# A change to a kernel

A Trainium2 kernel in raw Bass. Each change is traced through the code before it is run; then its result is given, and at the end why.

## The inputs

From the reference program:

~~~python
kernel_name = 'mk_prb_d2_jaxref_r2_f0c7f4'
~~~

The reference program's inputs, by name, type and shape:

~~~text
L0_attn_x: float32 [2, 4096, 512]
L0_attn_w1_w: float32 [512, 512]
L0_attn_w1_b: float32 [512]
L0_attn_v1_w: float32 [512, 512]
L0_attn_v1_b: float32 [512]
L0_attn_w2_w: float32 [512, 512]
L0_attn_w2_b: float32 [512]
L0_attn_conv_w: float32 [512, 1, 3]
L0_attn_A: float32 [512, 16]
L0_attn_B_ssm: float32 [512, 16]
L0_attn_C_ssm: float32 [512, 16]
L0_attn_D_ssm: float32 [512]
L0_ffn_weight: float32 [512, 512]
L0_ffn_bias: float32 [512]
L1_attn_Wq: float32 [512, 512]
L1_attn_bq: float32 [512]
L1_attn_Wk: float32 [512, 512]
L1_attn_bk: float32 [512]
L1_attn_Wv: float32 [512, 512]
L1_attn_bv: float32 [512]
L1_attn_gamma: float32 [512]
L1_attn_beta: float32 [512]
L1_ffn_W_r: float32 [512, 512]
L1_ffn_W_k: float32 [512, 512]
L1_ffn_W_v: float32 [512, 512]
L1_ffn_mu_r: float32 [512]
L1_ffn_mu_k: float32 [512]
~~~

## The kernel

This version passes the check below. Parts that the changes do not touch are left out, as marked.

~~~python
import concourse.bass as bass
from concourse import mybir
P = 128
F32 = mybir.dt.float32
F32R = mybir.dt.float32r
U32 = mybir.dt.uint32
ALU = mybir.AluOpType
ACT = mybir.ActivationFunctionType
AX = mybir.AxisListType
LN_EPS = 1e-5
QBLOCK = 32
FP6_MAX = 7.5
SCALE_EPS = 1e-30
EXPONENT_BITS = 0x7F800000
ROUND_MAGIC = 1.5 * 2.0 ** 20
# ... lines 16 to 18 left out
CHUNK = 16
OCTET = 8
# ... lines 21 to 25 left out
        self.B, self.S, self.D = 2, 4096, 512
        self.KT = self.D // P
        self.T = self.B * self.S
# ... lines 29 to 42 left out
    def tile(self, name, shape, dt=F32):
        size = 4
        for n in shape[1:]:
            size *= n
        step = 256 if size >= 1024 else 32
        at = (self.at + step - 1) // step * step
        self.at = at + size
        assert self.at <= self.end, (name, self.at, self.end)
        self.begin[name] = at
        return self.nc.alloc_sbuf_tensor_at(name, shape, dt, offset=at)
# ... lines 53 to 66 left out
def wait_reuse(eng, sem, n, lag, per=1):
# ... lines 68 to 76 left out
def phase_project(nc, sh, ins, scr, keep, banks, mem):
    KT, D, GT, GN, NG, NGB, NS = sh.KT, sh.D, sh.GT, sh.GN, sh.NG, sh.NGB, sh.NS
    NO, NCB, B = sh.NO, sh.NCB, sh.B
    sb = mem.tile
    RING, TURNED_GROUPS = 6, 2
    def sem(name):
        return nc.alloc_semaphore(name)
# ... lines 84 to 88 left out
    ring = sb("b_ring", [P, KT, RING, NCB])
# ... lines 90 to 103 left out
    rows = sb("b_rows", [P, 2, GN])
# ... lines 105 to 118 left out
    z_done = sem("b_z_done")
# ... lines 120 to 125 left out
    XB, VB, KB = banks[2:4], banks[4:6], banks[6:8]
    TB = banks[0:2] + banks[6:8]
    ident, mask8, bits = keep["ident"], keep["mask8"], keep["bits"]
# ... lines 129 to 164 left out
        for kt in parts:
# ... lines 166 to 243 left out
    def gpsimd(pool):
# ... lines 245 to 270 left out
        for kt in range(2):
            pool.wait_ge(w_hi, kt + 1)
            nc.gpsimd.tensor_tensor(w1[:, 1, kt, :], w1_raw[:, kt, :], w1[:, 0, kt, :].bitcast(F32),
                                    ALU.subtract).then_inc(w1_lo[0], 1)
# ... lines 275 to 281 left out
    def vector(dve):
        def statistics(g):
            if g == 2:
                dve.wait_ge(x2_in, 32)
            elif g:
                dve.wait_ge(x_in, 32 * (g if g < 2 else g - 1))
            for t in range(GT):
                if g == 0:
                    dve.wait_ge(x_head[t], 16)
                ins_ = nc.vector.bn_stats(stats[:, t, :], x_stat(g)[:, t, :])
            ins_.then_inc(stat, 1)
            dve.wait_ge(stat, 4 * g + 1)
            nc.vector.memset(keep["beat"][:, :], 0.0)
            for t in range(GT):
                ins_ = nc.vector.bn_aggr(moments[:, t, :], stats[:, t, :])
            ins_.then_inc(stat, 1)
            dve.wait_ge(stat, 4 * g + 2)
            nc.vector.tensor_scalar(var_eps[:, :], moments[:, :, 1], LN_EPS, None, ALU.add).then_inc(stat, 1)
# ... lines 300 to 303 left out
        def normalise_tokens(g):
            tile = x_stat(g)
            for t in range(GT):
                nc.vector.tensor_scalar(tile[:, t, :], tile[:, t, :], moments[:, t, 0:1], rstd[:, t:t + 1],
                                        ALU.subtract, ALU.mult).then_inc(xn_done, 1)
        def normalise(g):
            dve.wait_ge(xc_in, 16 * (g - 1))
            dve.wait_ge(rows_in, 16 * (g - 1))
            for kt in range(KT):
                nc.vector.tensor_tensor(channels(g, kt), channels(g, kt), row(0), ALU.subtract).then_inc(xn_done, 1)
            for kt in range(KT):
                dve.wait_ge(xn_done, 2 * KT * (g - 1) + kt + 1)
                nc.vector.tensor_tensor(channels(g, kt), channels(g, kt), row(1), ALU.mult).then_inc(xn_done, 1)
        def low_part(g, kt):
            dve.wait_ge(hi_done, KT * g + kt + 1)
            nc.vector.tensor_tensor(xt[g % 2][:, 1, kt, :], normalised(g, kt), xt[g % 2][:, 0, kt, :].bitcast(F32),
                                    ALU.subtract).then_inc(lo_done, 1)
        def weight_low(tile, raw):
            for kt in range(KT):
                dve.wait_ge(w_hi, KT + kt + 1)
                nc.vector.tensor_tensor(tile[:, 1, kt, :], raw[:, kt, :],
                                        tile[:, 0, kt, :].bitcast(F32), ALU.subtract).then_inc(w_lo, 1)
        def side_terms(c, kt):
# ... lines 327 to 330 left out
            if q < NGB:
                nc.vector.scalar_tensor_tensor(z[:, kt, ::-1, :], x1_pair(b, q - 1, kt), before, z[:, kt, ::-1, :],
                                               ALU.mult, ALU.add).then_inc(left_done, 1)
                dve.wait_ge(left_done, n)
                nc.vector.scalar_tensor_tensor(z[:, kt, ::-1, :], x1_pair(b, q, kt), behind, z[:, kt, ::-1, :],
                                               ALU.mult, ALU.add).then_inc(right_done, 1)
                return
            nc.vector.scalar_tensor_tensor(z[:, kt, 0, :], x1_row(b, 14, kt), before, z[:, kt, 0, :],
                                           ALU.mult, ALU.add)
            nc.vector.scalar_tensor_tensor(z[:, kt, 1, 1:], x1_row(b, 15, kt)[:, 0:NCB - 1], before,
                                           z[:, kt, 1, 1:], ALU.mult, ALU.add).then_inc(left_done, 1)
            dve.wait_ge(left_done, n)
            nc.vector.scalar_tensor_tensor(z[:, kt, 0, 0:NCB - 1], x1_row(b, 0, kt)[:, 1:], behind,
                                           z[:, kt, 0, 0:NCB - 1], ALU.mult, ALU.add)
            nc.vector.scalar_tensor_tensor(z[:, kt, 1, :], x1_row(b, 1, kt), behind, z[:, kt, 1, :],
                                           ALU.mult, ALU.add).then_inc(right_done, 1)
        def state_rates(half):
            columns = slice(half * NO * NS // 2, (half + 1) * NO * NS // 2)
            if half == 0:
                dve.wait_ge(exp_done, 2)
                nc.vector.tensor_scalar(a_cr[:, :], a_cr[:, :], 1.0, None, ALU.add).then_inc(a_step, 1)
                dve.wait_ge(a_step, 1)
            nc.vector.reciprocal(a_cr[:, columns], a_cr[:, columns]).then_inc(a_step, 1)
            if half == 0:
                return
            nc.vector.tensor_scalar(a_cs[:, 0, :], a_cs[:, 0, :], 1.0, None, ALU.add).then_inc(a_step, 1)
            dve.wait_ge(a_step, 4)
            nc.vector.reciprocal(a_cs[:, 0, :], a_cs[:, 0, :]).then_inc(a_step, 1)
            nc.vector.tensor_tensor(out_pow[:, :, 0], abc[:, 1, :], abc[:, 2, :], ALU.mult).then_inc(a_step, 1)
        def state_powers(doublings):
            for j in doublings:
                n = 1 << j
                dve.wait_ge(a_step, 6 + 2 * j)
                nc.vector.tensor_tensor(a_cs[:, j + 1, :], a_cs[:, j, :], a_cs[:, j, :], ALU.mult).then_inc(a_step, 1)
                nc.vector.tensor_tensor(out_pow[:, :, n:2 * n], out_pow[:, :, 0:n],
                                        a_cs[:, j, :].unsqueeze(2).broadcast_to([P, NO, n]), ALU.mult)\
# ... lines 367 to 370 left out
            nc.vector.tensor_tensor(out_pow[:, :, CHUNK], out_pow[:, :, 0], a_cs[:, 4, :], ALU.mult).then_inc(a_step, 1)
            nc.vector.tensor_copy(keep["decay"][:, :], a_cs[:, 4, :]).then_inc(a_step, 1)
        def kernel_rows():
# ... lines 374 to 380 left out
            nc.vector.tensor_tensor(kpad[:, :, CHUNK - 1], kpad[:, :, CHUNK - 1], d_rows[:, :], ALU.add)\
              .then_inc(k_step, 1)
        def body(g):
# ... lines 384 to 389 left out
            elif g + 1 < NG:
# ... lines 391 to 408 left out
        for kt in (2, 3):
            dve.wait_ge(w_hi, kt + 1)
            nc.vector.tensor_tensor(w1[:, 1, kt, :], w1_raw[:, kt, :], w1[:, 0, kt, :].bitcast(F32),
                                    ALU.subtract).then_inc(w1_lo[1], 1)
        for kt in range(KT):
# ... lines 414 to 417 left out
    def scalar(act):
        def high_part(g, kt):
# ... lines 420 to 423 left out
            nc.scalar.activation(xt[g % 2][:, 0, kt, :], normalised(g, kt), ACT.Copy).then_inc(hi_done, 1)
        def weight_high(i, tile, raw):
            act.wait_ge(w_in[i], 16)
            for kt in range(KT):
                nc.scalar.activation(tile[:, 0, kt, :], raw[:, kt, :], ACT.Copy).then_inc(w_hi, 1)
        def middle(c, kt):
# ... lines 430 to 439 left out
            if q < NGB and q != 1 and (2 * q - 3) % RING != RING - 1:
                s = (2 * q - 3) % RING
                ins_ = nc.scalar.activation(z[:, kt, ::-1, :], ring[:, kt, s:s + 2, :], ACT.Copy, scale=tap)
            else:
                for i, r in pairs:
                    ins_ = nc.scalar.activation(z[:, kt, i, :], x1_row(b, r, kt), ACT.Copy, scale=tap)
            ins_.then_inc(mid_done, 1)
# ... lines 447 to 481 left out
        tokens = scr["x"][0].rearrange("(u i m) d -> i u m d", u=2, m=CHUNK)
        for t in range(2, GT):
            act.dma_start(xc[0][:, t, :], tokens[:, t // 2, t % 2, :]).then_inc(x_head[t], 16)
        act.dma_start(keep["consts"][:, :], ins["consts"]).then_inc(const_in, 16)
        act.dma_start(keep["cols"][:, :], ins["cols"]).then_inc(const_in, 16)
        weight_high(0, w1, w1_raw)
        act.dma_start(a_cr[:, :], ins["a_rows"]).then_inc(tab_in, 16)
        act.dma_start(abc[:, :, :], ins["abc"]).then_inc(tab_in, 16)
        act.dma_start(d_rows[:, :], ins["d_rows"]).then_inc(tab_in, 16)
        act.dma_start(keep["bv_row"][:, :], ins["L1_attn_bv"].rearrange("(o d) -> o d", o=1)).then_inc(tab_in, 16)
        act.wait_ge(const_in, 32)
        for kt in range(KT):
# ... lines 494 to 500 left out
    def tensor(pe):
        def turn_x(g, kt):
# ... lines 503 to 506 left out
            for t in range(GT):
                at = t % 2 * 2 + t // 2
                mm = pe.transpose(TB[kt][:, at * P:(at + 1) * P], x_stat(g)[:, t, kt * P:(kt + 1) * P], ident[:, :])
            mm.then_inc(t_full, 1)
        def body(g):
            x = xt[g % 2]
            for m in range(KT):
                if KT * g + m >= 2:
                    pe.wait_ge(x1_done, KT * g + m - 1)
                for kt in range(KT):
# ... lines 517 to 520 left out
                    mm = split_products(pe, XB[m % 2][:, :], [w1[:, j, kt, m * P:(m + 1) * P] for j in range(2)],
                                        [x[:, j, kt, :] for j in range(2)], kt == 0, kt == KT - 1)
                mm.then_inc(x1_full, 1)
            for m in range(KT):
                if KT * g + m >= 2:
                    pe.wait_ge(v_done, KT * g + m - 1)
                for kt in range(KT):
                    if g == 0 and m == 0:
                        pe.wait_ge(w_lo, kt + 1)
                    mm = split_products(pe, VB[m % 2][:, :], [v1[:, j, kt, m * P:(m + 1) * P] for j in range(2)],
                                        [x[:, j, kt, :] for j in range(2)], kt == 0, kt == KT - 1)
                mm.then_inc(v_full, 1)
# ... lines 533 to 553 left out
        for kt in range(KT):
# ... lines 555 to 558 left out
def phase_scan(nc, sh, ins, scr, keep, banks, areas, late, mix):
    KT, D, NO, NCB, NCH, NS, B = sh.KT, sh.D, sh.NO, sh.NCB, sh.NCH, sh.NS, sh.B
    Z, Y, TABS = 6, 4, 3
    turned_x, first_weight, tokens = [areas[n] for n in ("turned_x", "first_weight", "tokens")]
    project = keep["project"]
    def sem(name):
        return nc.alloc_semaphore(name)
    zo = [tokens.tile(f"c_z{i}", [P, NCH]) for i in range(3)]
    state = [tokens.tile(f"c_state{i}", [P, B, NCB]) for i in range(2)]
    into = [tokens.tile(f"c_into{i}", [P, OCTET, NS]) for i in range(TABS)]
    toep = [tokens.tile(f"c_toep{i}", [P, OCTET, CHUNK]) for i in range(TABS)]
    outof = [tokens.tile(f"c_outof{i}", [P, OCTET, CHUNK]) for i in range(TABS)]
# ... lines 571 to 582 stand in the diff
    tab_done = sem("c_tab_done")
    own_full, state_done = sem("c_own_full"), sem("c_state_done")
    y_full, y_done = sem("c_y_full"), sem("c_y_done")
    raw_in = [sem(f"c_raw_in{i}") for i in range(2)]
# ... lines 587 to 599 stand in the diff
    MIX_FINISH_AT = {50: 0, 57: 1, NO - 1: 2}
    keep["scan"] = {
        "y": [(y_stored[i], 16 * NO // Y) for i in range(Y)],
        "y_front": [(y_stored[i], 16 * NO * (KT - 1) // KT // Y) for i in range(Y)],
        "weights": (w_lo, 4 * KT), "y_taken": y_done,
    }
    def load_z(o):
        nc.sync.dma_start(zo[o % Z][:, :], z_of[o]).then_inc(z_in[o % Z], 16)
# ... lines 608 to 628 left out
    def gpsimd(pool):
# ... lines 630 to 632 left out
        blocks = mask8.unsqueeze(2).broadcast_to([P, OCTET, CHUNK])
        for o in range(NO):
# ... lines 635 to 637 left out
            for tile, rows in ((into[i], into_t[:, o, :]), (toep[i], toep_t[:, o, :]),
                               (outof[i], out_pow[:, o, 1:CHUNK + 1])):
                nc.gpsimd.tensor_tensor(tile[:, :, :], rows.unsqueeze(1).broadcast_to([P, OCTET, CHUNK]), blocks,
                                        ALU.mult).then_inc(tab_done, 1)
# ... lines 642 to 649 left out
    def vector(dve):
        def scan(o):
            dve.wait_ge(own_full, o + 1)
            if o >= 2:
                dve.wait_ge(y_full, o - 1)
            rate = keep["decay"][:, o:o + 1].broadcast_to([P, NCB - 1])
            for b in range(B):
                nc.vector.tensor_tensor_scan(state[o % 2][:, b, 1:], rate, SB[o % 2][:, b * NCB:(b + 1) * NCB - 1],
                                             0.0, ALU.mult, ALU.add).then_inc(state_done, 1)
        def weight_low(i, kt, tile, raw):
# ... lines 660 to 692 stand in the diff
        dve.wait_ge(zeroed, 2)
        scan(0)
# ... lines 695 to 706 stand in the diff
                weight_low(i, kt, *((w2, w2_raw), (wk, wk_raw))[i])
            if o == MIX_IN_AT:
                mix["shift"]()
            if MIX_PREPARE_AT <= o < MIX_PREPARE_AT + 3 * mix["steps"]:
                mix["prepare_step"](*divmod(o - MIX_PREPARE_AT, mix["steps"]))
            if o - 2 in MIX_TURN_AT:
                mix["low_q"](MIX_TURN_AT[o - 2])
            if o == MIX_HEAD_AT:
                mix["gate_front"](0)
    def scalar(act):
        def take(o):
# ... lines 718 to 720 left out
            nc.scalar.activation(yo[o % Y][:, :], YB[o % 2][:, :], ACT.Copy).then_inc(y_done, 1)
# ... lines 722 to 724 left out
        def weight_high(i, kt, tile, raw):
            if kt == 0:
                act.wait_ge(raw_in[i], 16 * KT)
            nc.scalar.activation(tile[:, 0, kt, :], raw[:, kt, :], ACT.Copy).then_inc(w_hi, 1)
        pieces = [(w2_raw, "L0_attn_w2_w", raw_in[0]), (wk_raw, "L1_attn_Wk", raw_in[1]),
                  (wv, "L1_attn_Wv", late["wv_in"])]
        for o in range(NO):
            take(o)
            if QUANTISED_AT <= o < QUANTISED_AT + KT:
# ... lines 734 to 739 stand in the diff
                    act.wait_ge(*project["v"][h])
                act.wait_ge(*project["powers"])
            if WEIGHT_PIECES_AT <= o < WEIGHT_PIECES_AT + 2 * 3 * KT and (o - WEIGHT_PIECES_AT) % 2 == 0:
# ... lines 743 to 754 stand in the diff
            store(o)
            if MIX_IN_AT <= o < MIX_IN_AT + 3:
                mix["normalise_input"](o - MIX_IN_AT)
            if o == MIX_BANKS_AT + 6:
                mix["set_sums"](0)
                mix["set_keys"](0)
            if o == MIX_HEAD_AT:
# ... lines 762 to 765 left out
                mix["normalise_input"](3)
            if o >= NO - 2:
                mix["set_sums"](o - NO + 3)
    def tensor(pe):
        def own(o):
            pe.wait_ge(z_in[o % Z], 16 * (o // Z + 1))
            pe.wait_ge(tab_done, 3 * (o + 1))
            if o >= 2:
# ... lines 774 to 786 stand in the diff
            if o + 1 < NO:
                own(o + 1)
            if o >= 2:
                pe.wait_ge(y_done, o - 1)
            pe.matmul(YB[o % 2][:, :], toep[o % TABS][:, :, :].rearrange("p c m -> p (c m)"), zo[o % Z][:, :],
                      start=True, stop=False)
# ... lines 793 to 800 stand in the diff
                mix["turn_q"](MIX_TURN_AT[o])
    return sync, gpsimd, vector, scalar, tensor
def phase_mix(nc, sh, ins, scr, keep, banks, areas, late):
    KT, D, NT, NTB, B, NCB, NCH = sh.KT, sh.D, sh.NT, sh.NTB, sh.B, sh.NCB, sh.NCH
    sp, pool, dve, act, pe = nc.sync, nc.gpsimd, nc.vector, nc.scalar, nc.tensor
    tables, second_weight, front, rest = [areas[n].tile for n in ("tables", "second_weight", "tokens", "rest")]
    NBL = D // QBLOCK
    Q, PREP = 4, 7
    HD = D // HEADS
    HP = P // HD
    def sem(name):
        return nc.alloc_semaphore(name)
    w2, wf, wk, wv = late["w2"], late["wf"], late["wk"], late["wv"]
# ... lines 814 to 821 left out
    ut, u_raw = [tile for tile, raw in u_pair], [raw for tile, raw in u_pair]
# ... lines 823 to 832 left out
    q_max = rest("d_q_max", [P, NBL])
    q_inv = rest("d_q_inv", [P, NBL])
    q_scale = rest("d_q_scale", [P, 2, NBL])
# ... lines 836 to 862 left out
    BA, BB, BX, BK = banks[0:4]
    BG = banks[4:8]
    ident = keep["ident"]
# ... lines 866 to 873 left out
    keep["mix"] = {
        "q_turned": (q_full, NT), "biases_read": (x2_set, NT), "sums_made": (x2_full, NT), "sums": (x2_done, NT),
# ... lines 876 to 892 left out
    def load_x(N):
# ... lines 894 to 897 left out
        rows = scr["x"][b].rearrange("(h i m) d -> h i m d", h=2, m=CHUNK)
        sp.dma_start(xs[N % Q][:, :], rows[h, :, m, :]).then_inc(x_ld[N % Q], 16)
    def load_part(name, pair, parts, done):
        b, m = pair // CHUNK, pair % CHUNK
        tile = {"y": u_raw, "v": v_raw}[name][pair % 2]
        cols = scr[name].rearrange("(k p) m n -> p m k n", p=P)[:, m, parts, b * NCB:(b + 1) * NCB]
# ... lines 904 to 913 left out
    def sync(sp):
# ... lines 915 to 918 left out
        for N in range(NT + 1):
# ... lines 920 to 925 left out
            if N < NT:
                sp.wait_ge(x2_done, N + 1)
                sp.dma_start(scr["x2"][N * P:(N + 1) * P, :], x2[N % Q][:, :]).then_inc(x2_st[N % Q], 16)
            if N + Q < NT:
                load_x(N + Q)
            if N and N % 2 == 0:
                pair = N // 2 - 1
                sp.wait_ge(n_copy, N)
                sp.dma_start(scr["xnt"].rearrange("(k p) t -> p k t", p=P)[:, :, pair * 2 * P:(pair + 1) * 2 * P],
# ... lines 935 to 940 left out
    def finish_quantising(N):
        tile = xq[N % 3]
        pool.wait_ge(prep, PREP * (N + 1))
        nc.gpsimd.tensor_tensor(tile[:, :], tile[:, :], magic[:, N % 2, :], ALU.subtract).then_inc(q_sub, 1)
        pool.wait_ge(q_sub, N + 1)
        nc.gpsimd.tensor_tensor(tile[:, :].rearrange("p (b e) -> p b e", e=QBLOCK),
                                tile[:, :].rearrange("p (b e) -> p b e", e=QBLOCK),
                                q_scale[:, N % 2, :].unsqueeze(2).broadcast_to([P, NBL, QBLOCK]),
                                ALU.mult).then_inc(q_done, 1)
# ... lines 950 to 954 left out
    def join_biases():
        pool.wait_ge(const_in, 16 * 3)
        nc.gpsimd.tensor_tensor(res_bias[:, :], res_bias[:, :], xn[1][:, :], ALU.add).then_inc(bias_done, 1)
    def gpsimd(pool):
        def low_u(pair, parts=slice(0, KT)):
            pool.wait_ge(u_hi, steps_u(pair, parts))
            tile = ut[pair % 2]
            nc.gpsimd.tensor_tensor(tile[:, 1, parts, :], u_raw[pair % 2][:, parts, :],
                                    tile[:, 0, parts, :].bitcast(F32), ALU.subtract).then_inc(u_lo, 1)
        def add_keys(M):
# ... lines 965 to 968 left out
            nc.gpsimd.tensor_tensor(kacc[b][:, :], kacc[b][:, :], kr[M % 2][:, :], ALU.add).then_inc(kacc_done, 1)
        def root(N):
# ... lines 971 to 974 left out
            nc.gpsimd.tensor_scalar(keep["shift1"][:, N:N + 1], keep["rstd1"][:, N:N + 1], moments[N % 2][:, 0:1],
                                    -1.0, ALU.mult, ALU.mult).then_inc(norm_done, 1)
# ... lines 977 to 1001 left out
    def load_bias(i):
        tile, name = ((res_bias, "L0_attn_w2_b"), (xn[1], "L0_ffn_bias"), (bk, "L1_attn_bk"))[i]
        load_row(act, tile, ins[name]).then_inc(const_in, 16)
    def high_u(pair, parts=slice(0, KT)):
        act.wait_ge(gated, steps_u(pair, parts))
        nc.scalar.activation(ut[pair % 2][:, 0, parts, :], u_raw[pair % 2][:, parts, :], ACT.Copy).then_inc(u_hi, 1)
    def high_q(N):
        act.wait_ge(q_full, N + 1)
        nc.scalar.activation(qt[N % 2][:, 0, :, :], BB[:, :].rearrange("p (k t) -> p k t", k=KT), ACT.Copy)\
# ... lines 1011 to 1018 left out
    def set_sums(N):
# ... lines 1020 to 1022 left out
        elif N in (1, 2):
# ... lines 1024 to 1026 left out
        nc.scalar.activation(sum_bank(N)[:, :], res_bias[:, :], ACT.Copy).then_inc(x2_set, 1)
    def set_keys(M):
        if M == 0:
            act.wait_ge(bank_open, 2)
        elif M == NT - 2:
# ... lines 1032 to 1034 left out
        nc.scalar.activation(keys_bank(M)[:, :], bk[:, :], ACT.Copy).then_inc(k_set, 1)
    def scalar(act):
# ... lines 1037 to 1045 left out
        def take_turned(M):
# ... lines 1047 to 1049 left out
            nc.scalar.activation(turned(M), turn_bank(M)[:, :].rearrange("p (k t) -> p k t", k=KT), ACT.Copy)\
# ... lines 1051 to 1053 left out
            nc.scalar.activation(nt[M % 2][:, 0, :, :], turn_bank(M)[:, :].rearrange("p (k t) -> p k t", k=KT), ACT.Copy)\
              .then_inc(n_hi, 1)
        def normalise_sums(N):
# ... lines 1057 to 1066 left out
            nc.scalar.activation(nat[N % Q][:, 0, :], xn[N % 2][:, :], ACT.Copy).then_inc(nat_hi, 1)
# ... lines 1068 to 1080 left out
        def take_products(b):
# ... lines 1082 to 1084 left out
            for c in range(KT):
                nc.scalar.activation(gt[:, c, :], BG[c][:, :], ACT.Copy).then_inc(g_done, 1)
# ... lines 1087 to 1117 left out
        for kt in range(KT):
            layer["plain_high"](kt)
        for kt in range(KT):
# ... lines 1121 to 1137 left out
    def prepare_step(N, k):
        tile, p = xq[N % 3], N % 2
        blocks = tile[:, :].rearrange("p (b e) -> p b e", e=QBLOCK)
        if k:
            dve.wait_ge(prep, PREP * N + k)
        if k == 0:
            dve.wait_ge(xq_done, N + 1)
            ins_ = nc.vector.tensor_reduce(q_max[:, :], blocks, AX.X, ALU.max, apply_absolute_value=True)
        elif k == 1:
            if N >= 2:
                dve.wait_ge(q_done, N - 1)
            ins_ = nc.vector.tensor_scalar(q_scale[:, p, :], q_max[:, :], 1.0 / FP6_MAX, SCALE_EPS, ALU.mult, ALU.max)
        elif k == 2:
            ins_ = nc.vector.reciprocal(q_inv[:, :], q_scale[:, p, :])
        elif k == 3:
            ins_ = nc.vector.tensor_tensor(blocks, blocks, q_inv[:, :].unsqueeze(2).broadcast_to([P, NBL, QBLOCK]),
                                           ALU.mult)
        elif k == 4:
            ins_ = nc.vector.tensor_scalar(magic[:, p, :].bitcast(U32), tile[:, :].bitcast(U32), EXPONENT_BITS, None,
                                           ALU.bitwise_and)
        elif k == 5:
            ins_ = nc.vector.tensor_scalar(magic[:, p, :], magic[:, p, :], 1.0, ROUND_MAGIC, ALU.max, ALU.mult)
        else:
            ins_ = nc.vector.tensor_tensor(tile[:, :], tile[:, :], magic[:, p, :], ALU.add)
        ins_.then_inc(prep, 1)
    def vector(dve):
# ... lines 1164 to 1200 left out
        def values(b):
            dve.wait_ge(kv_full, b + 1)
            dve.wait_ge(keep["set"], 3)
            for j in range(HP):
                rows = slice(j * HD, (j + 1) * HD)
# ... lines 1206 to 1208 left out
        def sums_column(b):
            dve.wait_ge(kc_full, b + 1)
            for j in range(HP):
                rows = slice(j * HD, (j + 1) * HD)
# ... lines 1213 to 1266 left out
        for kt in range(KT):
            layer["plain_low"](kt)
        sums_row(B - 1)
        for kt in range(KT):
# ... lines 1271 to 1273 left out
    def turn_in(dst, src, s):
        for kt in range(KT):
            mm = pe.transpose(dst[:, kt * P:(kt + 1) * P], src[:, kt * P:(kt + 1) * P], ident[:, :])
# ... lines 1277 to 1296 left out
    def tensor(pe):
        def parts(tile, kt):
            return [tile[:, j, kt, :] for j in range(2)]
        def outer(M):
# ... lines 1301 to 1309 left out
            for c in range(KT):
                cols = slice(c * P, (c + 1) * P)
                for i, j in ((0, 0), (0, 1), (1, 0)):
                    mm = pe.matmul(BG[c][:, :], s[:, i, cols], r[:, j, :], start=M % NTB == 0 and i == j,
# ... lines 1314 to 1318 left out
        def values(b):
            pe.wait_ge(ks_done, b + 1)
            pe.wait_ge(g_done, KT * (b + 1))
            for t in range(KT):
# ... lines 1323 to 1325 left out
                mm = pe.matmul(BA[:, cols], ksum_row[:, cols], keep["bv_row"][:, cols], start=False, stop=True)
            mm.then_inc(kv_full, 1)
        def sums_column(b):
            pe.wait_ge(kv_done, HP * (2 * b + 1))
            for t in range(KT):
                mm = pe.matmul(BA[:, t:t + 1], kacc[b][:, t * P:(t + 1) * P], ones[:, :], start=True, stop=True)
            mm.then_inc(kc_full, 1)
        pe.wait_ge(late["wv_in"], 16 * KT)
        def forward(N, last):
            pe.wait_ge(x2_set, N + 1)
            pe.wait_ge(q_lo, N + 1)
            for kt in range(KT):
                mm = split_products(pe, sum_bank(N)[:, :], parts(qt[N % 2], kt), parts(wf, kt), False,
                                    last and kt == KT - 1, True)
            return mm
        def scanned(N, channels=range(KT), last=False):
            u, cols = ut[N // 2 % 2], slice(N % 2 * P, (N % 2 + 1) * P)
            for kt in channels:
                mm = split_products(pe, sum_bank(N)[:, :], [u[:, j, kt, cols] for j in range(2)], parts(w2, kt), False,
# ... lines 1345 to 1351 left out
        def keys(M):
            pe.wait_ge(n_lo, M + 1)
            pe.wait_ge(k_set, M + 1)
            for kt in range(KT):
                mm = split_products(pe, keys_bank(M)[:, :], parts(nt[M % 2], kt), parts(wk, kt), False, kt == KT - 1,
# ... lines 1357 to 1414 left out
def phase_second_layer(nc, sh, ins, scr, keep, banks, areas, ahead):
    sp, pool, dve, act, pe = nc.sync, nc.gpsimd, nc.vector, nc.scalar, nc.tensor
    front = keep["mix"]
    KT, D, GT, GN, NG, NGB, NCB, B = sh.KT, sh.D, sh.GT, sh.GN, sh.NG, sh.NGB, sh.NCB, sh.B
    HD = D // HEADS
    HP = P // HD
    KVC = P + HP
    small = areas["tables"].tile
    def over(tile, name, shape, dt=F32, skip=0):
        return nc.alloc_sbuf_tensor_at(name, shape, dt, offset=Stretch.begin[tile] + skip)
    def sem(name):
        return nc.alloc_semaphore(name)
# ... lines 1427 to 1431 left out
    w_raw = [ahead["raw"]] + [over(tile, f"e_w_raw{i}", [P, KT, D], F32, skip) for i, tile, skip in lows]
# ... lines 1433 to 1436 left out
    ring = [over(tile, f"e_ring{i}", [P, 2, KT, GN], F32R) for i, tile in enumerate(("d_ut0", "d_wf"))]
# ... lines 1438 to 1477 left out
    KQB, RVB, CB = [banks[i] for i in (2, 1, 3, 0)], banks[4:6], banks[6:8]
# ... lines 1479 to 1498 left out
    def sync(sp):
# ... lines 1500 to 1513 left out
        for g in range(NG):
# ... lines 1515 to 1519 left out
            rows = scr["out"][b].rearrange("(h i m) d -> i m h d", h=2, m=CHUNK)
# ... lines 1521 to 1588 left out
    def scalar(act):
# ... lines 1590 to 1650 left out
        load_row(act, gamma, ins["L1_attn_gamma"]).then_inc(const_in, 16)
        load_row(act, beta, ins["L1_attn_beta"]).then_inc(const_in, 16)
        for g in range(NG):
            body(g)
    def weight_low(i, kt):
        dve.wait_ge(w_hi, HI + KT * i + kt + 1)
        nc.vector.tensor_tensor(w_lo_t[i][:, kt, :], w_raw[i][:, kt, :], w_hi_t[i][:, kt, :].bitcast(F32),
                                ALU.subtract).then_inc(w_lo, 1)
    def mix_sum(g, m, kt, mu):
# ... lines 1660 to 1664 left out
        nc.vector.scalar_tensor_tensor(mixed[kt % 2][:, :], current(g % 2, kt), mu[:, kt:kt + 1],
                                       prev[kt % 2][:, :], ALU.mult, ALU.add).then_inc(mix_done, 1)
# ... lines 1667 to 1670 left out
    def low(slot, kt, src):
        nc.vector.tensor_tensor(ring[slot][:, 1, kt, :], src, ring[slot][:, 0, kt, :].bitcast(F32),
                                ALU.subtract).then_inc(lo_done, 1)
# ... lines 1674 to 1676 left out
    def set_rests():
        for tile, mu in ((rest_k, mu_k), (rest_r, mu_r)):
            nc.vector.tensor_scalar(tile[:, :], mu, -1.0, 1.0, ALU.mult, ALU.add).then_inc(set_done, 1)
    def vector(dve):
# ... lines 1681 to 1683 left out
        def body(g):
# ... lines 1685 to 1687 left out
            for m in range(KT):
# ... lines 1689 to 1691 left out
                nc.vector.tensor_tensor(keys[:, 1, m, :], mixed[m % 2][:, :], keys[:, 0, m, :].bitcast(F32),
                                        ALU.subtract).then_inc(kl_done, 1)
# ... lines 1694 to 1726 left out
        def gated(g, t):
# ... lines 1728 to 1732 left out
            nc.vector.tensor_tensor(ff[t % 2][:, :], RVB[t % 2][:, :], gate[:, t, :], ALU.mult).then_inc(ff_done, 1)
        def attention(g, t):
# ... lines 1735 to 1743 left out
            nc.vector.reciprocal(rden[:, :, :, :].rearrange("p c a j -> p (c a j)"),
# ... lines 1745 to 1748 left out
            for c in range(2):
                sums = CB[c][:, 0:2 * KVC].rearrange("p (a x) -> p a x", a=2)[:, :, 0:P]
                nc.vector.tensor_tensor(
                    att[t % 2][:, c * 2 * P:(c + 1) * 2 * P].rearrange("p (a j d) -> p a j d", a=2, j=HP),
                    sums.rearrange("p a (j d) -> p a j d", j=HP),
                    rden[:, c, :, :].unsqueeze(3).broadcast_to([P, 2, HP, HD]), ALU.mult).then_inc(c_done, 1)
        def tile_stats(g, t):
# ... lines 1756 to 1764 left out
            nc.vector.tensor_scalar(var_eps[:, :], moments[t % 2][:, 1:2], LN_EPS, None, ALU.add).then_inc(stat, 1)
            nc.vector.scalar_tensor_tensor(y[t][:, :], y[t][:, :], moments[t % 2][:, 0:1], gamma[:, :],
                                           ALU.subtract, ALU.mult).then_inc(scaled, 1)
        def tile_out(g, h, t):
# ... lines 1769 to 1772 left out
            nc.vector.scalar_tensor_tensor(x2[h][:, t, :], y[t][:, :], rstd[t][:, :], x2[h][:, t, :],
                                           ALU.mult, ALU.add).then_inc(out_done, 1)
# ... lines 1775 to 1777 left out
    def channels_out(g, j, slot, w, done, m):
        if j == 1:
            pe.wait_ge(kr_done, KT * g + m + 1)
        elif g:
# ... lines 1782 to 1784 left out
        for kt in range(KT):
# ... lines 1786 to 1789 left out
            mm = split_products(pe, KQB[m][:, :], [w[i][:, kt, m * P:(m + 1) * P] for i in range(2)],
                                [ring[slot][:, i, kt, :] for i in range(2)], kt == 0, kt == KT - 1)
        mm.then_inc(done, 1)
# ... lines 1793 to 1800 left out
    def tensor(pe):
        def tokens_out(t, left, w, parts=None):
            for kt in range(KT):
                if parts is not None:
                    pe.wait_ge(lo_done, parts + kt + 1)
                mm = split_products(pe, RVB[t % 2][:, :], [left[:, i, kt, t * P:(t + 1) * P] for i in range(2)],
                                    [w[i][:, kt, :] for i in range(2)], kt == 0, kt == KT - 1)
            return mm
        def attention(g, t):
# ... lines 1810 to 1812 left out
            for a in range(KT):
                mm = pe.matmul(CB[a // 2][:, a % 2 * KVC:(a % 2 + 1) * KVC], qt[:, a, t * P:(t + 1) * P],
                               keep["kv"][:, b, a, :], start=True, stop=True)
            mm.then_inc(c_full, 1)
# ... lines 1817 to 1853 left out
INPUTS = ["L0_attn_x", "L0_attn_w1_w", "L0_attn_w1_b", "L0_attn_v1_w", "L0_attn_v1_b", "L0_attn_w2_w",
          "L0_attn_w2_b", "L0_attn_conv_w", "L0_attn_A", "L0_attn_B_ssm", "L0_attn_C_ssm", "L0_attn_D_ssm",
          "L0_ffn_weight", "L0_ffn_bias", "L1_attn_Wq", "L1_attn_bq", "L1_attn_Wk", "L1_attn_bk",
# ... lines 1857 to 1881 left out
        block.tensor(tensor)
def two_layer_kernel(nc, ins, out):
    sh = Shapes()
    KT, D, T, NT, NS, NO, B = sh.KT, sh.D, sh.T, sh.NT, sh.NS, sh.NO, sh.B
    def dram(name, shape, dt=F32):
        return nc.dram_tensor(name, shape, dt, kind="Internal").ap()
    scr = {
# ... lines 1889 to 1894 stand in the diff
        "y": dram("scr_y", [D, CHUNK, sh.NCH]),
        "x2": dram("scr_x2", [T, D]),
        "xnt": dram("scr_xnt", [D, T]),
    }
    mem = Stretch(nc, SBUF_AT)
    keep = {
        "kv": mem.tile("kv", [P, B, KT, P + 4]),
# ... lines 1902 to 1917 left out
    keep["ident"] = keep["consts"][:, 0:P]
    keep["mask8"] = keep["consts"][:, P:P + OCTET]
    keep["bits"] = keep["consts"][:, P + OCTET:P + 16]
    keep["col"] = {name: keep["cols"][:, i * KT:(i + 1) * KT]
                   for i, name in enumerate(["b1", "bv1", "bq", "mu_r", "mu_k"])}
    keep["col"]["conv"] = keep["cols"][:, 5 * KT:8 * KT].rearrange("p (k c) -> p k c", k=KT)
    for name in ("set", "tables_in", "rows_in", "w_hi", "w_lo"):
        keep[name] = nc.alloc_semaphore(name)
    keep["x_ld"] = [nc.alloc_semaphore(f"x_ld{i}") for i in range(4)]
    banks = [nc.alloc_psum_tensor(f"bank{i}", [P, 512], F32) for i in range(8)]
# ... lines 1928 to 1930 left out
    ahead["lo"], ahead["raw"] = top.low_tile("e_w_lo0", [P, KT, D])
    ahead["hi"] = top.tile("e_w_hi0", [P, KT, D], F32R)
    under = Stretch(nc, SBUF_END - 9 * weight, SBUF_END - 2 * weight)
    late = {}
    for name in ("w2", "wf", "wk"):
        late[name], late[f"{name}_raw"] = under.split_tile(f"d_{name}", [P, KT, D])
    late["wv"] = under.tile("d_wv", [P, KT, D])
    late["wv_in"] = nc.alloc_semaphore("late_wv_in")
# ... lines 1939 to 1941 left out
    project = phase_project(nc, sh, ins, scr, keep, banks, Stretch(nc, after_tables))
# ... lines 1943 to 1948 left out
    mix, mix_ahead = phase_mix(nc, sh, ins, scr, keep, banks, mix_areas, late)
    scan = phase_scan(nc, sh, ins, scr, keep, banks, {
        "first_weight": Stretch(nc, places[0], places[1]),
        "tokens": Stretch(nc, places[2], places[3]),
        "turned_x": Stretch(nc, places[3], places[4]),
    }, late, mix_ahead)
    layer = phase_second_layer(nc, sh, ins, scr, keep, banks, mix_areas, ahead)
    run_phases(nc, "two_layers", (project, scan, mix, layer))
def kernel(**inputs):
# ... lines 1958 to 1961 left out
    arrays, ins = {}, {}
    raw = {name: np.ascontiguousarray(inputs[name]) for name in INPUTS}
    KT, OCT, NS = 4, 64, 16
    def per_partition(a):
        return a.reshape(KT, P, -1).transpose(1, 0, 2).reshape(P, -1)
    def by_octet(a):
        return a.reshape(OCT, OCTET, NS).transpose(1, 2, 0).reshape(P, OCT)
# ... lines 1969 to 1974 stand in the diff
    rows = raw["L0_attn_A"].reshape(OCT, OCTET, NS).transpose(1, 0, 2)
    laid["a_rows"] = np.repeat(rows[:, None], CHUNK, axis=1).reshape(P, OCT * NS)
    laid["abc"] = np.stack([by_octet(raw[n]) for n in ("L0_attn_A", "L0_attn_B_ssm", "L0_attn_C_ssm")], axis=1)
    laid["d_rows"] = raw["L0_attn_D_ssm"].reshape(OCT, OCTET).T
    consts = np.zeros((P, P + 16), np.float32)
    p = np.arange(P)
    consts[p, p] = 1.0
# ... lines 1982 to 1985 left out
    laid["consts"] = consts
    for name, a in laid.items():
        a = np.ascontiguousarray(a)
        arrays[f"in_{name}"] = a
        ins[name] = nc.dram_tensor(f"in_{name}", a.shape, mybir.dt.from_np(a.dtype), kind="ExternalInput").ap()
    out = nc.dram_tensor("out", inputs["L0_attn_x"].shape, F32, kind="ExternalOutput").ap()
    two_layer_kernel(nc, ins, out)
    r = run_bass_kernel_spmd(nc, [arrays], core_ids=[0])
    return r.results[0]["out"]
~~~

## The check

Each version is built for the chip and then run in the instruction-level simulator with its race detector on. The run must end, and the outputs must be finite and agree with the reference within bounds. A version can fail by a data race, a semaphore race, a deadlock, NaN or inf, wrong values, a read of memory that it has not written, or a refusal by the build. The simulator fills memory that was never written with NaN and refuses most reads of bytes that still belong to an earlier tile. The race detector takes semaphore waits and drains, with what follows from them, as order. Queue order serves between TensorE's matmuls and transposes, except in the row-tile case below; on another engine it does not order a compute instruction's write after an earlier compute instruction's read, whatever the distance. It also counts as data races, when nothing orders them, two engines on one PSUM bank and 32-partition quadrant, reads included; two matmuls from different row tiles of one tiling mode into one bank and quadrant; and two Pool instructions in which different Q7 cores both read or both write the same 16 partitions, the cores being counted from each operand's start partition. A wait on an engine's compute instruction covers its earlier compute instructions. Most reads of SBUF or PSUM bytes last written under another tensor's name are refused, padding included.

## Change 1, to the kernel above

~~~diff
--- before.py
+++ after.py
@@ -571,12 +571,12 @@
     zo += [first_weight.tile(f"c_z{i}", [P, NCH]) for i in range(3, Z)]
     yo = [first_weight.tile(f"c_y{i}", [P, NCH]) for i in range(Y)]
     q_max = first_weight.tile("c_q_max", [P, KT * D // QBLOCK])
-    q_scale = first_weight.tile("c_q_scale", [P, KT * D // QBLOCK])
-    q_inv = first_weight.tile("c_q_inv", [P, KT * D // QBLOCK])
+    q_cols = first_weight.tile("c_q_cols", [P, KT, QBLOCK])
+    q_turned = first_weight.tile("c_q_turned", [P, KT, QBLOCK])
     wf_nat = turned_x.tile("c_wf_nat", [P, KT * D])
     q_work = turned_x.tile("c_q_work", [P, KT * D])
     w2, wf, wk, wv = late["w2"], late["wf"], late["wk"], late["wv"]
-    w2_raw, wk_raw = late["w2_raw"], late["wk_raw"]
+    w2_raw, wf_raw, wk_raw = late["w2_raw"], late["wf_raw"], late["wk_raw"]
     z_in = [sem(f"c_z_in{i}") for i in range(Z)]
     y_stored = [sem(f"c_y_stored{i}") for i in range(Y)]
     zeroed = sem("c_zeroed")
@@ -587,13 +587,13 @@
     wf_in = sem("c_wf_in")
     w_hi, w_lo = keep["w_hi"], keep["w_lo"]
     HI = 2 * KT
-    q_step, f_turned, f_hi = sem("c_q_step"), sem("c_f_turned"), sem("c_f_hi")
-    FB, YB, SB = banks[0:4], banks[4:6], banks[6:8]
+    q_step, f_hi = sem("c_q_step"), sem("c_f_hi")
+    YB, SB = banks[4:6], banks[6:8]
     into_t, toep_t, out_pow, mask8 = keep["into_t"], keep["toep_t"], keep["out_pow"], keep["mask8"]
-    ident = keep["ident"]
     z_of = scr["z"].rearrange("(o c) r n -> o (c r) n", c=OCTET)
     y_of = scr["y"].rearrange("(o c) m n -> o (c m) n", c=OCTET)
-    TURN_AT, WEIGHTS_AT, QUANTISE_AT = 24, 32, 10
+    ROUNDED_AT, WEIGHTS_AT, SCALES_AT, SCALES_OUT_AT, ROWS_IN_AT, QUANTISE_AT = 28, 32, 14, 18, 20, 22
+    SCALE_STEPS, QUANTISE_STEPS = 3 + KT, 6
     QUANTISED_AT, WEIGHT_PIECES_AT, BIASES_AT = 1, 6, 30
     MIX_IN_AT, MIX_PREPARE_AT, MIX_BANKS_AT, MIX_HEAD_AT = 38, 40, 42, 61
     MIX_TURN_AT = {56: 0, 60: 1}
@@ -660,33 +660,42 @@
             dve.wait_ge(w_hi, HI + KT * i + kt + 1)
             nc.vector.tensor_tensor(tile[:, 1, kt, :], raw[:, kt, :], tile[:, 0, kt, :].bitcast(F32),
                                     ALU.subtract).then_inc(w_lo, 1)
-        blocks = wf_nat[:, :].rearrange("p (b e) -> p b e", e=QBLOCK)
-        NB = KT * D // QBLOCK
-        def wide(tile):
-            return tile[:, :].unsqueeze(2).broadcast_to([P, NB, QBLOCK])
+        def scale_step(k):
+            if k:
+                dve.wait_ge(q_step, min(k, 3))
+            scales = q_cols[:, :, KT * KT:2 * KT * KT]
+            if k == 0:
+                dve.wait_ge(wf_in, 32 * KT)
+                ins_ = nc.vector.tensor_reduce(q_max[:, :], wf_nat[:, :].rearrange("p (b e) -> p b e", e=QBLOCK), AX.X,
+                                               ALU.max, apply_absolute_value=True)
+            elif k == 1:
+                for t in range(KT):
+                    ins_ = nc.vector.tensor_scalar(scales[:, t, :].rearrange("p (s k) -> p k s", k=KT),
+                                                   q_max[:, t * KT * KT:(t + 1) * KT * KT]
+                                                   .rearrange("p (k s) -> p k s", k=KT),
+                                                   1.0 / FP6_MAX, SCALE_EPS, ALU.mult, ALU.max)
+            elif k == 2:
+                ins_ = nc.vector.reciprocal(q_cols[:, :, 0:KT * KT], scales)
+            else:
+                ins_ = nc.vector.transpose(q_turned[:, k - 3, :], q_cols[:, k - 3, :])
+            ins_.then_inc(q_step, 1)
         def quantise_step(k):
-            dve.wait_ge(wf_in, 16 * KT)
-            if k:
-                dve.wait_ge(q_step, k)
+            dve.wait_ge(q_step, SCALE_STEPS + k)
+            wf_turned = wf_raw[:, :, :].rearrange("p k d -> p (k d)")
             if k == 0:
-                ins_ = nc.vector.tensor_reduce(q_max[:, :], blocks, AX.X, ALU.max, apply_absolute_value=True)
+                dve.wait_ge(wf_in, 16 * (2 * KT + KT + 2))
+                ins_ = nc.vector.tensor_tensor(wf_turned, wf_turned, q_work[:, :], ALU.mult)
             elif k == 1:
-                ins_ = nc.vector.tensor_scalar(q_scale[:, :], q_max[:, :], 1.0 / FP6_MAX, SCALE_EPS, ALU.mult, ALU.max)
+                ins_ = nc.vector.tensor_scalar(q_work[:, :].bitcast(U32), wf_turned.bitcast(U32), EXPONENT_BITS,
+                                               None, ALU.bitwise_and)
             elif k == 2:
-                ins_ = nc.vector.reciprocal(q_inv[:, :], q_scale[:, :])
+                ins_ = nc.vector.tensor_scalar(q_work[:, :], q_work[:, :], 1.0, ROUND_MAGIC, ALU.max, ALU.mult)
             elif k == 3:
-                ins_ = nc.vector.tensor_tensor(blocks, blocks, wide(q_inv), ALU.mult)
+                ins_ = nc.vector.tensor_tensor(wf_turned, wf_turned, q_work[:, :], ALU.add)
             elif k == 4:
-                ins_ = nc.vector.tensor_scalar(q_work[:, :].bitcast(U32), wf_nat[:, :].bitcast(U32), EXPONENT_BITS,
-                                               None, ALU.bitwise_and)
-            elif k == 5:
-                ins_ = nc.vector.tensor_scalar(q_work[:, :], q_work[:, :], 1.0, ROUND_MAGIC, ALU.max, ALU.mult)
-            elif k == 6:
-                ins_ = nc.vector.tensor_tensor(wf_nat[:, :], wf_nat[:, :], q_work[:, :], ALU.add)
-            elif k == 7:
-                ins_ = nc.vector.tensor_tensor(wf_nat[:, :], wf_nat[:, :], q_work[:, :], ALU.subtract)
+                ins_ = nc.vector.tensor_tensor(wf_turned, wf_turned, q_work[:, :], ALU.subtract)
             else:
-                ins_ = nc.vector.tensor_tensor(blocks, blocks, wide(q_scale), ALU.mult)
+                ins_ = nc.vector.tensor_tensor(wf_turned, wf_turned, wf_nat[:, :], ALU.mult)
             ins_.then_inc(q_step, 1)
         for i in range(2):
             nc.vector.memset(state[i][:, :, 0:1], 0.0).then_inc(zeroed, 1)
@@ -695,12 +704,17 @@
         for o in range(NO):
             if o + 1 < NO:
                 scan(o + 1)
-            if QUANTISE_AT <= o < QUANTISE_AT + 9:
+            if SCALES_AT <= o < SCALES_AT + 3:
+                scale_step(o - SCALES_AT)
+            if o == SCALES_AT + 3:
+                for k in range(3, SCALE_STEPS):
+                    scale_step(k)
+            if QUANTISE_AT <= o < QUANTISE_AT + QUANTISE_STEPS:
                 quantise_step(o - QUANTISE_AT)
-            if TURN_AT <= o - 2 < TURN_AT + KT:
-                kt = o - 2 - TURN_AT
+            if ROUNDED_AT <= o - 2 < ROUNDED_AT + KT:
+                kt = o - 2 - ROUNDED_AT
                 dve.wait_ge(f_hi, kt + 1)
-                nc.vector.tensor_tensor(wf[:, 1, kt, :], FB[kt][:, :], wf[:, 0, kt, :].bitcast(F32), ALU.subtract)\
+                nc.vector.tensor_tensor(wf[:, 1, kt, :], wf_raw[:, kt, :], wf[:, 0, kt, :].bitcast(F32), ALU.subtract)\
                   .then_inc(w_lo, 1)
             if WEIGHTS_AT <= o < WEIGHTS_AT + 2 * KT:
                 i, kt = divmod(o - WEIGHTS_AT, KT)
@@ -734,6 +748,17 @@
                 t = o - QUANTISED_AT
                 act.dma_start(wf_nat[:, t * D:(t + 1) * D], ins["L0_ffn_weight"][t * P:(t + 1) * P, :])\
                    .then_inc(wf_in, 16)
+            if o == SCALES_OUT_AT:
+                act.wait_ge(q_step, SCALE_STEPS)
+                for s in range(P // QBLOCK):
+                    act.dma_start(scr["f_scales"].rearrange("c (t s i) -> s c t i", t=KT, s=P // QBLOCK)[s],
+                                  q_turned[s * QBLOCK:(s + 1) * QBLOCK, :, :]).then_inc(wf_in, 16)
+            if o == ROWS_IN_AT:
+                act.wait_ge(wf_in, 16 * (2 * KT + KT))
+                for w, tile in enumerate((q_work, wf_nat)):
+                    rows = bass.AP(scr["f_scales"].tensor, w * KT * KT * D,
+                                   [[KT * D, P // QBLOCK], [0, QBLOCK], [1, KT * D]])
+                    act.dma_start(tile[:, :], rows).then_inc(wf_in, 16)
             if o == WEIGHT_PIECES_AT:
                 for h in range(2):
                     act.wait_ge(*project["z"][h])
@@ -743,12 +768,15 @@
                 i, kt = divmod((o - WEIGHT_PIECES_AT) // 2, KT)
                 tile, name, done = pieces[i]
                 act.dma_start(tile[:, kt, :], ins[name][:, kt, :]).then_inc(done, 16)
+            if WEIGHT_PIECES_AT <= o < WEIGHT_PIECES_AT + 2 * KT and (o - WEIGHT_PIECES_AT) % 2:
+                kt = (o - WEIGHT_PIECES_AT) // 2
+                act.dma_start(wf_raw[:, kt, :], ins["ffn_turned"][:, kt, :]).then_inc(wf_in, 16)
             if o in (BIASES_AT, BIASES_AT + 2, BIASES_AT + 4):
                 mix["load_bias"]((o - BIASES_AT) // 2)
-            if TURN_AT <= o - 1 < TURN_AT + KT:
-                kt = o - 1 - TURN_AT
-                act.wait_ge(f_turned, kt + 1)
-                nc.scalar.activation(wf[:, 0, kt, :], FB[kt][:, :], ACT.Copy).then_inc(f_hi, 1)
+            if ROUNDED_AT <= o - 1 < ROUNDED_AT + KT:
+                kt = o - 1 - ROUNDED_AT
+                act.wait_ge(q_step, SCALE_STEPS + QUANTISE_STEPS)
+                nc.scalar.activation(wf[:, 0, kt, :], wf_raw[:, kt, :], ACT.Copy).then_inc(f_hi, 1)
             if WEIGHTS_AT <= o < WEIGHTS_AT + 2 * KT:
                 i, kt = divmod(o - WEIGHTS_AT, KT)
                 weight_high(i, kt, *((w2, w2_raw), (wk, wk_raw))[i])
@@ -774,13 +802,6 @@
                 pe.wait_ge(state_done, B * (o - 1))
             pe.matmul(SB[o % 2][:, :], into[o % TABS][:, :, :].rearrange("p c s -> p (c s)"), zo[o % Z][:, :],
                       start=True, stop=True).then_inc(own_full, 1)
-        def turn_weight(kt):
-            if kt == 0:
-                pe.wait_ge(q_step, 9)
-            for ot in range(KT):
-                mm = pe.transpose(FB[kt][:, ot * P:(ot + 1) * P], wf_nat[:, ot * D + kt * P:ot * D + (kt + 1) * P],
-                                  ident[:, :])
-            mm.then_inc(f_turned, 1)
         own(0)
         pe.wait_ge(*project["v_taken"])
         for o in range(NO):
@@ -793,8 +814,6 @@
             pe.wait_ge(state_done, B * (o + 1))
             pe.matmul(YB[o % 2][:, :], outof[o % TABS][:, :, :].rearrange("p c m -> p (c m)"),
                       state[o % 2][:, :, :].rearrange("p b n -> p (b n)"), start=False, stop=True).then_inc(y_full, 1)
-            if TURN_AT <= o < TURN_AT + KT:
-                turn_weight(o - TURN_AT)
             if o == MIX_BANKS_AT:
                 mix["open_banks"]()
             if o in MIX_TURN_AT:
@@ -1889,6 +1908,7 @@
         "x": ins["L0_attn_x"],
         "out": out,
         "rows": dram("scr_rows", [sh.NG, 2, sh.GT, P]),
+        "f_scales": dram("scr_f_scales", [QBLOCK, D]),
         "kern": dram("scr_kern", [NO, OCTET, 2 * CHUNK]),
         "z": dram("scr_z", [D, CHUNK, sh.NCH]),
         "v": dram("scr_v", [D, CHUNK, sh.NCH]),
@@ -1969,6 +1989,7 @@
     laid = {name: a for name, a in raw.items() if name not in PACKED}
     for name in TURNED:
         laid[name] = raw[name].T.reshape(KT, P, 512).transpose(1, 0, 2)
+    laid["ffn_turned"] = raw["L0_ffn_weight"].T.reshape(KT, P, 512).transpose(1, 0, 2)
     laid["cols"] = np.concatenate([per_partition(raw[n]) for n in COLUMNS]
                                   + [per_partition(raw["L0_attn_conv_w"])], axis=1)
     laid["x_turned"] = raw["L0_attn_x"].reshape(2, 256, 8, 2, KT, P).transpose(0, 2, 5, 4, 3, 1).reshape(16, P, KT, 512)
~~~

### Trace

1. The hunks in order.
- Tiles: `q_scale`, `q_inv` become `q_cols`, `q_turned`, each [P,4,32]; `wf_raw` is taken from `late`.
- Names: `f_turned`, `FB` and `ident` go. Step constants become 14, 18, 20, 22 and 28.
- DVE: `scale_step` is new and `quantise_step` is rewritten on `wf_raw`, `q_work`, `wf_nat`.
- DVE loop: the schedule moves; `wf[:,1]` is made from `wf_raw` at o=30..33.
- ACT: four scale stores at o=18 and two row loads at o=20.
- ACT: `ffn_turned` loads at o=7,9,11,13, and `wf[:,0]` from `wf_raw` at o=29..32.
- PE: `turn_weight` and its calls are removed.
- DRAM and host: `scr_f_scales` [32,512] and `ffn_turned` are added.

2. Space. `first_weight` holds three `c_z` and four `c_y` tiles of 2048 bytes (NCH=512): 14336. With `c_q_max` 256 and 512+512 the end is 15616, against 15104 before. The name and the [P,2,KT,D] weight form suggest 16384 bytes, but `places` is left out. The growth is 512 bytes and stays under that figure.

3. Does `wf_raw` have its own bytes? `under` spans 9-2=7 weights and holds three `split_tile` results plus `wv`. If each split took three weights the sum would be 10, so each takes two and raw lies over half of its tile. The in-place form `tile[:, 1, kt, :] = raw[:, kt, :] - tile[:, 0, kt, :]` points to half 1. Then the Copy from `wf_raw` writes half 0 and leaves raw intact. The DVE subtract overwrites each `wf_raw[:,kt,:]` at its own addresses, after `dve.wait_ge(f_hi, kt + 1)`. Later reads use the `wf` name that wrote those bytes last.

4. Could the DMA into `wf_raw` overtake the projection? Its first trip is o=7. At o=6 ACT passes waits on `project["z"][h]`, `project["v"][h]` and `powers`, the same gate as for `w2_raw` in that stretch. The added DMAs follow those waits on the issuing engine.

5. `wf_in` counts. `wf_nat` loads at o=1..4 give 64; `wf_raw` loads give 128. DVE at o=14 waits `32 * KT` = 128, and no other increment is issued until q_step reaches 7, so all eight loads have landed. The stores at o=18 bring 192 = 16*(8+4), which ACT waits for at o=20. The row loads bring 224 = 16*(8+4+2), which DVE waits for at o=22. Each threshold needs every DMA issued so far, so partial completions cannot fill it.

6. `q_step` counts. Trips k=0,1,2 give 3. Trip 1 issues four instructions and signals on the last; the wait for 2 covers the earlier ones. At o=17 trips 3..6 each wait for 3, write separate `q_turned` slices and reach 7 = SCALE_STEPS. `quantise_step(0)` waits 7, trip 1 waits 8, trip 5 waits 12 and leaves 13. ACT at o=29 waits 13. In-place chains on DVE therefore have a wait between every pair, including the `q_work` overwrite in trip 1 after its read in trip 0.

7. Scale layout. `q_max` column is t*16+k*4+s. Step 1 writes `q_cols[p,t,16+s*4+k]`, and the reciprocal fills columns 0..15, so all 32 are written before the transpose. The Trainium skill's VectorE page gives a DVE transpose as independent 32×32 blocks; thus `q_turned[q*32+c,t,i]` = `q_cols[q*32+i,t,c]`. The store for s=q puts this in `f_scales[c, t*128+q*32+i]`, which is output row o at code c.

8. Row loads. The AP starts at w*8192 with strides [2048,4],[0,32],[1,2048]. Partition s*32+e receives rows c=w*16+s*4+k, with k*512+o along the free axis. Host data has `wf_raw[p,kt,o]` = W[o,kt*128+p], whose block is kt*4+s for p=s*32+e. Partition 37 with kt=2 uses s=1, code 6, block 9; column 293 divided by 32 is also 9. w=0 sends inverses to `q_work`, w=1 scales to `wf_nat`. The order multiply, mask, max/magic, add, subtract, multiply matches the removed arithmetic.

9. Are the DMA operands legal? The source repeats by stride 0, and the Trainium skill's DMA page allows a source to repeat. The SBUF side takes its partitions from dim 0. Ranks differ, [4,32,2048] against [128,2048], with equal counts of 262144; nothing printed shows a refusal. The builder's view of that difference stays the open point.

10. DRAM and reuse order. Four stores touch disjoint columns of `f_scales`; the loads follow the full count 192. The `wf_nat` overwrite at o=20 follows the reduce through q_step 7. `q_work` is first written at o=20, past the o=6 gate. `load_bias` on ACT starts at o=30, after the o=29 wait for 13, so a tile laid over either buffer is ordered there.

11. Can the new waits form a cycle? DVE at o=14 needs ACT's issue at o=13. `take(13)` needs PE trip 13 and `scan(13)`, done in DVE trip 12. ACT at o=18 needs DVE o=17, whose added steps depend only on that finished wf_in wait. DVE o=22 needs ACT o=20, which needs `scan(20)` from DVE o=19. ACT o=29 needs DVE o=27; DVE o=30 needs ACT o=29, which needs `scan(29)` from DVE o=28. Last trip: DVE o=33 needs ACT o=32 and `scan(32)` from o=31. No cycle.

12. Shared `w_lo`. The wf lows (o=30..33) now interleave with w2 lows at o=32,33, so a count of 8 no longer means wf is complete. The printed consumer of these lows is `"weights": (w_lo, 4 * KT)`: 4 from v1 plus 12 here equals 16, every increment up to the end of the scan, so that wait still covers all three weights.

13. Removed PE block. It wrote banks 0..3, and the sums later accumulate with start False on ACT-written data, which by the Trainium skill's PSUM page needs set bits. Projection writes `XB` banks 2,3 over 512 columns and banks 0,1 with fp32 turns of 128 columns each, and `mix["open_banks"]()` at o=42 stays. Its body and any narrow projection use are left out. The printed writes to banks 2,3 leave the bits set there.

14. No printed line fails. The riskiest new access is the row load over live `wf_nat`; `act.wait_ge(wf_in, 16 * (2 * KT + KT))`, behind the q_step 7 wait, closes it. Residual risk lies in the DMA rank difference and the hidden bank opening. The forecast is a pass.

Verdict before the run: it passes the check (chance of passing: 77 in 100).

### Result

The version passed the check. It also gave the right result on a Trainium2 chip.

## Why change 1 passed

A near version failed with a data race:

~~~text
RaceCondition: Single-core race (core 0)
WRITE(d_wf_raw_69) without proper synchronization with prior op READ(b_zt1_86) that updates b_z_stored1 to 480, but this WRITE only waited on b_z_stored1 >= 464. Both are SDMA packets (numbered per (queue, engine) ring, over the whole run, in the order their producers registered them): prior is packets on HWDGE queue of SP (qSPDynamicHW) engines 0,1,2,3,4,5,6,7,8,9,10,11,12,13,14,15 (#230 on engine 0); current is packets on HWDGE queue of Activation (qActDynamicHW) engines 0,1,2,3,4,5,6,7,8,9,10,11,12,13,14,15 (#10 on engine 0): different DMA queues, and nothing but a waited semaphore orders p [cut]
[cut]
~~~

From that version to this one:

~~~diff
--- before.py
+++ after.py
@@ -593,5 +593,5 @@
     z_of = scr["z"].rearrange("(o c) r n -> o (c r) n", c=OCTET)
     y_of = scr["y"].rearrange("(o c) m n -> o (c m) n", c=OCTET)
-    ROUNDED_AT, WEIGHTS_AT, SCALES_AT, SCALES_OUT_AT, ROWS_IN_AT, QUANTISE_AT = 24, 32, 9, 14, 16, 18
+    ROUNDED_AT, WEIGHTS_AT, SCALES_AT, SCALES_OUT_AT, ROWS_IN_AT, QUANTISE_AT = 28, 32, 14, 18, 20, 22
     SCALE_STEPS, QUANTISE_STEPS = 3 + KT, 6
     QUANTISED_AT, WEIGHT_PIECES_AT, BIASES_AT = 1, 6, 30
@@ -749,5 +749,4 @@
                 act.dma_start(wf_nat[:, t * D:(t + 1) * D], ins["L0_ffn_weight"][t * P:(t + 1) * P, :])\
                    .then_inc(wf_in, 16)
-                act.dma_start(wf_raw[:, t, :], ins["ffn_turned"][:, t, :]).then_inc(wf_in, 16)
             if o == SCALES_OUT_AT:
                 act.wait_ge(q_step, SCALE_STEPS)
@@ -770,4 +769,7 @@
                 tile, name, done = pieces[i]
                 act.dma_start(tile[:, kt, :], ins[name][:, kt, :]).then_inc(done, 16)
+            if WEIGHT_PIECES_AT <= o < WEIGHT_PIECES_AT + 2 * KT and (o - WEIGHT_PIECES_AT) % 2:
+                kt = (o - WEIGHT_PIECES_AT) // 2
+                act.dma_start(wf_raw[:, kt, :], ins["ffn_turned"][:, kt, :]).then_inc(wf_in, 16)
             if o in (BIASES_AT, BIASES_AT + 2, BIASES_AT + 4):
                 mix["load_bias"]((o - BIASES_AT) // 2)
~~~

The easiest place to break was the first write into `wf_raw`. In the near version `act.dma_start(wf_raw[:, t, :], ...)` stood under the `QUANTISED_AT` branch, at o=1..4. Its message names that pair: a write of `d_wf_raw_69` on the Activation queue against a projection store on the SP queue that reads `b_zt1_86`. The store raises `b_z_stored1` to 480, while the write was ordered only behind 464. The shared bytes thus still belonged to a z store that the write was not ordered behind.

In this version the four loads are issued at o=7, 9, 11 and 13. The ACT stream has by then passed `act.wait_ge(*project["z"][h])` for both h, under `if o == WEIGHT_PIECES_AT` at o=6. The deciding rule comes from the message, "different DMA queues, and nothing but a waited semaphore orders", and the Trainium skill's DMA page agrees that only the full completion count shows a DMA has landed.

The constants had to move with the loads. `scale_step(0)` waits for `wf_in` at 128, which needs the load issued at ACT o=13. With `SCALES_AT` 9, DVE would stop at o=9 before `scan(13)`, on which ACT o=13 depends: likely a deadlock, not run. At 14 the wait comes after `scan(13)`, done in DVE trip 12.

The trace in hindsight. Step 4 decided it: it put the first `wf_raw` load at o=7, behind the z waits of o=6, exactly the order the near version lacked. Step 11 covers the other half, `scan(13)` being done in DVE trip 12. Step 14 ranked the row load over live `wf_nat` as riskiest, whereas the failure of the near version lay in the `wf_raw` loads. Step 2 rested on the unprinted `places`, step 3 on inferring the split layout, and step 13 on the left-out body of `open_banks` and unprinted projection writes. The result settles the doubt about the DMA's differing ranks and about the opened banks, in the simulator and on the chip.

To carry over. When a change adds DMA loads into a buffer laid over an earlier phase's tiles, check that the issuing engine has already waited for the last store reading those bytes. If the loads move later, check that every wait counting them is still reached after the work they depend on.
